# A change to a kernel

A Trainium2 kernel in raw Bass. Each change is traced through the code before it is run; then its result is given, and at the end why.

## The inputs

The reference program's inputs, by name, type and shape:

~~~text
L0_attn_x: float32 [4, 1024, 128]
L0_attn_Wq: float32 [128, 1024]
L0_attn_bq: float32 [1024]
L0_attn_Wk: float32 [128, 1024]
L0_attn_bk: float32 [1024]
L0_attn_Wv: float32 [128, 1024]
L0_attn_bv: float32 [1024]
L0_attn_Wo: float32 [1024, 128]
L0_attn_bo: float32 [128]
L0_ffn_gate_w: float32 [8, 128]
L0_ffn_expert_bias: float32 [8]
L0_ffn_w_up: float32 [8, 512, 128]
L0_ffn_w_down: float32 [8, 128, 512]
~~~

## The kernel

This version passes the check below. Parts that the changes do not touch are left out, as marked.

~~~python
from contextlib import ExitStack
import numpy as np
import concourse.bass as bass
from concourse import mybir
P = 128
B, T, D = 4, 1024, 128
NTOK = B * T
NTILE = NTOK // P
TPB = 4
BLK = TPB * P
NBLK = NTOK // BLK
E, I, TOPK = 8, 512, 2
CH = I // P
PAIR = 2
NP = CH // PAIR
NPB = E * NP
H, DH = 16, 64
HD = H * DH
NHP = HD // P
VZ = DH + 1
UPB = T // BLK
LN_EPS, GATE_EPS, DEN_EPS = 1e-5, 1e-6, 1e-6
# ... lines 23 to 25 left out
ALU = mybir.AluOpType
ACT = mybir.ActivationFunctionType
AX_X = mybir.AxisListType.X
RMAX = bass.bass_isa.ReduceOp.max
CORE = 2.0 ** -23
ONE = 2.0 ** 14
FEATURE = 2.0 ** -19
BIAS_ONE = 2.0 ** 11
XSCALE = 4096.0
W_UP, W_DOWN, W_QKV, W_OUT = range(4)
def constants():
# ... lines 37 to 39 left out
    trig_rows = np.concatenate([np.tile(cos, (DH, 1)), np.tile(sin, (DH, 1))], 0)
# ... lines 41 to 48 left out
    return {
# ... lines 50 to 54 left out
        "c_rank": np.tile(np.arange(E, 0, -1, dtype=f), (P, 1)),
    }
def at_least(eng, sem, value):
    if isinstance(value, int) and value <= 0:
        return
    eng.wait_ge(sem, value)
def build(nc, d):
    with ExitStack() as ctx:
        def sb(name, shape, dt=F32):
            return ctx.enter_context(nc.sbuf_tensor(name, shape, dt))
        def sem(name):
            return ctx.enter_context(nc.semaphore(name))
# ... lines 67 to 128 left out
        arena_c = sb("arena_c", [P, 6784])
        def carve(arena):
            at = [0]
            def take(n, dt=F32):
                words = n * mybir.dt.size(dt) // 4
                view = arena[:, at[0]:at[0] + words]
                at[0] += words
                assert at[0] <= arena.shape[1], at[0]
                return view if dt == F32 else view.bitcast(dt)
            return take
# ... lines 139 to 172 left out
        bank = [ctx.enter_context(nc.psum_tensor(f"bank{i}", [P, 2, BLK], F32)) for i in range(4)]
# ... lines 174 to 187 left out
        const_ready = sem("const_ready")
        first_stats, first_mean, first_var, first_rstd, first_norm, first_tr, first_hi, first_lo = (
            sem(f"first_{n}") for n in "stats mean var rstd norm tr hi lo".split())
        max_part, max_all = sem("max_part"), sem("max_all")
# ... lines 192 to 201 left out
        def ffn_sems(k):
            names = ("up_done gelu_done hi_act hi_dve lo_done down_done wb_mm wb_copied y_used "
                     "acc_done acc_tr fin_st fin_ag fin_var fin_rstd fin_z fin_sum fin_x").split()
            return {n: sem(f"{n}{k}") for n in names}
# ... lines 206 to 212 left out
        def give(eng, *sems):
            for s in sems:
                eng.sem_inc(s, 1)
        def wait_apart(eng, sem, value):
            eng.wait_ge(sem, value)
            eng.sem_inc(passed, 1)
        block = ctx.enter_context(nc.Block())
        def blk_cols(n):
            return bass.ds(n * BLK, BLK)
        def tile_of(t3, n, t):
            return t3[:, bass.ds(n * TPB + t, 1), :].rearrange("p a d -> p (a d)")
        def before(n):
            return nc.s_assert_within(n - 1, 0, NBLK - 2,
                                      skip_runtime_bounds_check_because="stands under If(n > 0)")
        def after(n):
            return nc.s_assert_within(n + 1, 1, NBLK - 1,
                                      skip_runtime_bounds_check_because="stands under If(n < NBLK - 1)")
        HALF = NTILE // 2
        TPI = 8
        def first_ln_stats(v, half):
            v.wait_ge(in_x[half], 16)
            for t in range(half * HALF, (half + 1) * HALF):
                i = nc.vector.bn_stats(first_st6[:, t, :], x_tok[:, t, :])
            i.then_inc(first_stats, 1)
            v.wait_ge(first_stats, half + 1)
            for t in range(half * HALF, (half + 1) * HALF):
                i = nc.vector.bn_aggr(first_mv[:, t, :], first_st6[:, t, :])
            i.then_inc(first_mean, 1)
            v.wait_ge(first_mean, half + 1)
            tiles = slice(half * HALF, (half + 1) * HALF)
            nc.vector.tensor_scalar(first_var4[:, tiles], first_mv[:, tiles, 1], LN_EPS, 4.0, ALU.add, ALU.mult
                                    ).then_inc(first_var, 1)
        def first_ln_power(g, half):
            g.wait_ge(first_var, half + 1)
            tiles = slice(half * HALF, (half + 1) * HALF)
            nc.gpsimd.tensor_tensor(first_rstdh[:, tiles], first_var4[:, tiles], minus_half[:, tiles], ALU.pow
                                    ).then_inc(first_rstd, 1)
        def first_ln_apply(v, half):
            v.wait_ge(first_rstd, half + 1)
            with v.Fori(half * HALF // TPI, (half + 1) * HALF // TPI) as i:
                for t in range(TPI):
                    tile = bass.ds(i * TPI + t, 1)
                    op = nc.vector.tensor_scalar(
                        xnh[:, tile, :].rearrange("p a d -> p (a d)"), x_tok[:, tile, :].rearrange("p a d -> p (a d)"),
                        first_mv[:, tile, 0:1].rearrange("p a s -> p (a s)"), first_rstdh[:, tile],
                        ALU.subtract, ALU.mult)
                    if t % TPB == TPB - 1:
                        op.then_inc(first_norm, 1)
        def first_transpose(pe):
            pe.wait_ge(in_const, 16 * len(small))
            for n in range(NBLK):
                pe.wait_ge(first_norm, n + 1)
                for t in range(TPB):
                    i = nc.tensor.transpose(ps_first[n][:, t * P:(t + 1) * P], xnh[:, n * TPB + t, :], ident[:])
                i.then_inc(first_tr, 1)
            for n in range(NBLK):
                pe.wait_ge(first_hi, n + 1)
                for t in range(TPB):
                    i = nc.tensor.matmul(ps_first[n][:, t * E:(t + 1) * E], first_xT32[n][:, t * P:(t + 1) * P],
                                         gate_sb[:], start=True, stop=True)
                i.then_inc(gate_mm, 1)
        def first_copy(act):
            for n in range(NBLK):
                act.wait_ge(first_tr, n + 1)
                nc.scalar.activation(first_xT32[n], ps_first[n], ACT.Copy, scale=XSCALE)
                nc.scalar.activation(xT_hi[:, n * BLK:(n + 1) * BLK], ps_first[n], ACT.Copy, scale=XSCALE
                                     ).then_inc(first_hi, 1)
        def first_low(g):
            for n in range(NBLK):
                g.wait_ge(first_hi, n + 1)
                cols = slice(n * BLK, (n + 1) * BLK)
                nc.gpsimd.tensor_tensor(xT_lo[:, cols], first_xT32[n], xT_hi[:, cols], ALU.subtract
                                        ).then_inc(first_lo, 1)
        def first_logits(v):
            for n in range(NBLK):
                v.wait_ge(gate_mm, n + 1)
                read_logits(v, n, ps_first[n], 2.0 / XSCALE)
        def read_logits(v, n, ps, scale=2.0):
            nc.vector.scalar_tensor_tensor(
                logits[:, bass.ds(n * TPB, TPB), :], ps[:, 0:TPB * E].rearrange("p (t e) -> p t e", t=TPB), scale,
                gbias[:].unsqueeze(1).to_broadcast([P, TPB, E]), ALU.mult, ALU.add).then_inc(gate_read, 1)
        def ln_stats(v, r, n):
            for t in range(TPB):
                i = nc.vector.bn_stats(st6[:, t, :], tile_of(x_tok, n, t))
            i.then_inc(ln_read, 1)
            wait_apart(v, ln_read, r * NBLK + n + 1)
            for t in range(TPB):
                i = nc.vector.bn_aggr(mv[:, t, :], st6[:, t, :])
            i.then_inc(ln_mean, 1)
            v.wait_ge(ln_mean, r * NBLK + n + 1)
            nc.vector.tensor_scalar(var4[:], mv[:, :, 1], LN_EPS, 4.0, ALU.add, ALU.mult).then_inc(ln_var, 1)
        def ln_power(g, r, n):
            g.wait_ge(ln_var, r * NBLK + n + 1)
            nc.gpsimd.tensor_tensor(rstdh[:], var4[:], minus_half[:, 0:TPB], ALU.pow).then_inc(ln_rstd, 1)
        def ln_apply(v, r, n):
            v.wait_ge(ln_rstd, r * NBLK + n + 1)
            v.wait_ge(ln_hi, r * NBLK + n + 1)
            for t in range(TPB):
                i = nc.vector.tensor_scalar(xn_new[:, t, :], tile_of(x_tok, n, t), mv[:, t, 0:1], rstdh[:, t:t + 1],
                                            ALU.subtract, ALU.mult)
            i.then_inc(ln_norm, 1)
        def ln_transpose(pe, r, n):
            pe.wait_ge(ln_norm, r * NBLK + n + 1)
            for t in range(TPB):
                i = nc.tensor.transpose(ps_tr[:, t * P:(t + 1) * P], xn_new[:, t, :], ident[:])
            i.then_inc(ln_tr, 1)
        def ln_copy(act, r, n):
            act.wait_ge(ln_lo, r * NBLK + n + 1)
            if r:
                act.wait_ge(gate_mm, NBLK + n)
            act.wait_ge(ln_tr, r * NBLK + n + 1)
            nc.scalar.activation(xT32[:], ps_tr, ACT.Copy).then_inc(ln_copied, 1)
            if r:
                nc.scalar.activation(xnh[:, bass.ds(n * TPB, TPB), :], xn_new[:], ACT.Copy)
            nc.scalar.activation(xT_hi[:, blk_cols(n)], ps_tr, ACT.Copy, scale=XSCALE).then_inc(ln_hi, 1)
        def ln_low(v, r, n):
            v.wait_ge(ln_hi, r * NBLK + n + 2)
            nc.vector.scalar_tensor_tensor(xT_lo[:, blk_cols(n)], xT32[:], XSCALE, xT_hi[:, blk_cols(n)],
                                           ALU.mult, ALU.subtract).then_inc(ln_lo, 1)
        def gate_product(pe, r, n):
            pe.wait_ge(ln_hi, r * NBLK + n + 2)
            for t in range(TPB):
                i = nc.tensor.matmul(ps_tr[:, t * E:(t + 1) * E], xT32[:, t * P:(t + 1) * P], gate_sb[:],
                                     start=True, stop=True)
            i.then_inc(gate_mm, 1)
        def gate_logits(v, r, n):
            v.wait_ge(gate_mm, r * NBLK + n + 1)
            read_logits(v, n, ps_tr)
        GATE_BLOCKS, GATE_UNITS = (2, 3), (5, 6)
        GATE_SLOTS = (0, 3, 6, 8, 10, 12)
        GATE_STEPS_OF_UNIT = (0, 2, 3, 4, 6, 7)
        assert GATE_BLOCKS[1] < NBLK // 2 <= GATE_UNITS[0]
        GATE_BEFORE = (0, 1, 3, 5, 7, 9, 11, 13, 15, 18, 20, 22)
        GATE_STEPS = 25
# ... lines 347 to 351 left out
            def then(ins):
                ins.then_inc(gate_step, 1)
                step[0] += 1
                v.wait_ge(gate_step, step[0])
            def col(c):
                return gcol[:, c, tiles]
            def wide(c):
                return col(c).unsqueeze(2).to_broadcast([P, HALF, E])
# ... lines 360 to 402 left out
        GATE_PIECES = 12
        def gating_exp(act, i):
            tiles = slice((i % 2) * HALF, (i % 2 + 1) * HALF)
            act.wait_ge(gate_in, i + 1)
            nc.scalar.activation(gw[:, tiles, :], gt[:, tiles, :], ACT.Exp).then_inc(gate_exp, 1)
        def gating_transpose(pe, i, q, ps):
            pe.wait_ge(sw_split, i + 1)
            at_least(pe, sw_copied, 2 * i + q)
            for t in range(8):
                tile = (i % 2) * HALF + q * 8 + t
                op = nc.tensor.transpose(ps.bitcast(BF16)[:, t * P:(t + 1) * P], sw3[:, tile, :], ident_b[:])
            op.then_inc(sw_tr, 1)
        def gating_copy(act, i, q, ps):
            at = ((i % 2) * HALF + q * 8) * P
            act.wait_ge(sw_tr, 2 * i + q + 1)
            nc.scalar.activation(sw3T[:, at:at + 8 * P], ps.bitcast(BF16), ACT.Copy).then_inc(sw_copied, 1)
        def only(eng, n, turn):
            return eng.If(n == turn)
        LAG = 3
        def up(pe, S, n, m):
            for c in range(PAIR):
                cols = slice((m * PAIR + c) * P, (m * PAIR + c + 1) * P)
                dst = ps_pre[m % 2][:, c, :]
                nc.tensor.matmul(dst, wup_hi[:, cols], xT_hi[:, blk_cols(n)], start=True, stop=False)
                nc.tensor.matmul(dst, wup_hi[:, cols], xT_lo[:, blk_cols(n)], start=False, stop=False)
                i = nc.tensor.matmul(dst, wup_lo[:, cols], xT_hi[:, blk_cols(n)], start=False, stop=True)
            i.then_inc(S["up_done"], 1)
        def down(pe, S, m):
            e, q = divmod(m, NP)
            for c in range(PAIR):
                w = m * PAIR + c
                hi, lo = (h[m % 4][:, c * BLK:(c + 1) * BLK] for h in (h_hi, h_lo))
                first, last = (q == 0 and c == 0), (q == NP - 1 and c == PAIR - 1)
                nc.tensor.matmul(ps_y[e % 2], wdn_hi[:, w, :], hi, start=first, stop=False)
                nc.tensor.matmul(ps_y[e % 2], wdn_hi[:, w, :], lo, start=False, stop=False)
                i = nc.tensor.matmul(ps_y[e % 2], wdn_lo[:, w, :], hi, start=False, stop=last)
            i.then_inc(S["down_done"], 1)
        def finish_transpose(pe, k, p):
            S = ffn[k]
            pe.wait_ge(S["acc_done"], (E - 1) * p + E)
            if k == 0:
                pe.wait_ge(ln_hi, p + 1)
            for t in range(TPB):
                i = nc.tensor.transpose(ps_tr[:, t * P:(t + 1) * P], acc[:, t * P:(t + 1) * P], ident[:])
            i.then_inc(S["acc_tr"], 1)
        def finish_stats(v, k, p):
            S = ffn[k]
            v.wait_ge(S["acc_tr"], p + 2)
            for t in range(TPB):
                i = nc.vector.bn_stats(fst6[:, t, :], ps_tr[:, t * P:(t + 1) * P])
            i.then_inc(S["fin_st"], 1)
            wait_apart(v, S["fin_st"], p + 1)
            for t in range(TPB):
                i = nc.vector.bn_aggr(fmv[:, t, :], fst6[:, t, :])
            i.then_inc(S["fin_ag"], 1)
            v.wait_ge(S["fin_ag"], p + 1)
            nc.vector.tensor_scalar(fvar4[:], fmv[:, :, 1], LN_EPS, 4.0, ALU.add, ALU.mult).then_inc(S["fin_var"], 1)
        def finish_apply(v, k, p):
            S = ffn[k]
            v.wait_ge(S["fin_rstd"], p + 1)
            for t in range(TPB):
                i = nc.vector.tensor_scalar(zt[:, t, :], ps_tr[:, t * P:(t + 1) * P], fmv[:, t, 0:1],
                                            frstdh[:, t:t + 1], ALU.subtract, ALU.mult)
            i.then_inc(S["fin_z"], 1)
        def finish_power(g, k, p):
            S = ffn[k]
            g.wait_ge(S["fin_var"], p + 1)
            nc.gpsimd.tensor_tensor(frstdh[:], fvar4[:], minus_half[:, 0:TPB], ALU.pow).then_inc(S["fin_rstd"], 1)
        def finish_sum(g, k, p):
            S = ffn[k]
            wait_apart(g, S["fin_z"], p + 1)
            tiles = bass.ds(p * TPB, TPB)
            nc.gpsimd.tensor_tensor(zt, zt, xnh[:, tiles, :], ALU.add).then_inc(S["fin_sum"], 1)
            wait_apart(g, S["fin_sum"], p + 1)
            nc.gpsimd.tensor_tensor(x_tok[:, tiles, :], x_tok[:, tiles, :], zt, ALU.add).then_inc(S["fin_x"], 1)
        def ffn_pe(pe, k):
            S = ffn[k]
            if k == 0:
                pe.wait_ge(w_up_ready, 1)
                pe.wait_ge(first_lo, NBLK)
            else:
                pe.wait_ge(ln_lo, NBLK + 2)
            for m in range(LAG):
                if m > 1:
                    pe.wait_ge(S["gelu_done"], m - 1)
                up(pe, S, 0, m)
            if k == 0:
                for q in range(2):
                    gating_transpose(pe, 0, q, ps_wb)
                pe.wait_ge(w_dn_ready, 1)
            else:
                pe.wait_ge(a["att_sum"], NBLK + 1)
            pe.wait_ge(sw_copied, 4 * k + 2)
            with pe.Fori(0, NBLK) as n:
                for m in range(NPB):
                    e = m // NP
                    if m % NP == 0:
                        pe.wait_ge(S["y_used"], E * n + e + 1)
                    pe.wait_ge(S["lo_done"], NPB * n + m + 1)
                    down(pe, S, m)
                    if m < NPB - LAG:
                        pe.wait_ge(S["gelu_done"], NPB * n + m + LAG - 1)
                        up(pe, S, n, m + LAG)
                    else:
                        with pe.If(n < NBLK - 1):
                            pe.wait_ge(S["gelu_done"], NPB * n + m + LAG - 1)
                            if m == NPB - LAG and k:
                                pe.wait_ge(ln_lo, NBLK + n + 3)
                            up(pe, S, after(n), m + LAG - NPB)
                    if m == 0:
                        with only(pe, n, GATE_BLOCKS[1] + 1):
                            pe.wait_ge(sw_copied, 4 * k + 4)
                    if m % NP == 0:
                        pe.wait_ge(S["wb_copied"], E * n + e + 1)
                        nc.tensor.matmul(ps_wb, pick[:, e, :], sw3T[:, blk_cols(n)], start=True, stop=True
                                         ).then_inc(S["wb_mm"], 1)
                    if m == 1:
                        with pe.If(n > 0):
                            finish_transpose(pe, k, before(n))
                    if m == 12 and k == 0:
                        with pe.If(n > 0):
                            pe.wait_ge(S["fin_z"], n)
                            ln_transpose(pe, 0, before(n))
                    if m == 12 and k:
                        with pe.If(n < 1):
                            ln_transpose(pe, 1, NBLK - 1)
                    if m == 14 and k:
                        with pe.If(n < 1):
                            gate_product(pe, 1, NBLK - 1)
                    if m in (14, 15):
                        with only(pe, n, GATE_BLOCKS[1]):
                            if k:
                                pe.wait_ge(S["fin_z"], GATE_BLOCKS[1])
                            else:
                                pe.wait_ge(ln_hi, GATE_BLOCKS[1] + 1)
                            gating_transpose(pe, 2 * k + 1, m - 14, ps_tr)
            if k:
                finish_transpose(pe, k, NBLK - 1)
        def ffn_act(act, k):
            S = ffn[k]
            def hidden(n, m):
                g = NPB * n + m
                act.wait_ge(S["up_done"], g + 1)
                at_least(act, S["lo_done"], g - 1)
                nc.scalar.activation(h32[m % 2], ps_pre[m % 2][:, :, :].rearrange("p c t -> p (c t)"), ACT.Gelu,
                                     scale=s_pre[:, 0:1]).then_inc(S["gelu_done"], 1)
                if m % 2 == 0:
                    act.wait_ge(S["gelu_done"], g + 1)
                    nc.scalar.activation(h_hi[m % 4], h32[m % 2], ACT.Copy, scale=s_h[:, 0:1]).then_inc(S["hi_act"], 1)
            for m in range(LAG):
                if m == LAG - 1 and k == 0:
                    for q in range(2):
                        gating_copy(act, 0, q, ps_wb)
                hidden(0, m)
            with act.Fori(0, NBLK) as n:
                for m in range(NPB):
# ... lines 559 to 569 left out
                    if m % NP == 0:
# ... lines 571 to 573 left out
                        nc.scalar.activation(wb_sb[e % 2], ps_wb, ACT.Copy, scale=s_y[:, 0:1]
                                             ).then_inc(S["wb_copied"], 1)
                    if m == 13 and k == 0:
                        with act.If(n > 0):
                            ln_copy(act, 0, before(n))
                    if m == 13 and k:
                        with act.If(n < 1):
                            ln_copy(act, 1, NBLK - 1)
        def ffn_dve(v, k):
            S = ffn[k]
            def split(n, m, credit=False):
                g = NPB * n + m
                src, hi, lo = h32[m % 2], h_hi[m % 4], h_lo[m % 4]
                if m % 2 == 0:
                    v.wait_ge(S["hi_act"], (NPB // 2) * n + m // 2 + 1)
                else:
                    v.wait_ge(S["gelu_done"], g + 1)
                    nc.vector.tensor_scalar(hi, src, s_h[:, 0:1], None, ALU.mult).then_inc(S["hi_dve"], 1)
                    v.wait_ge(S["hi_dve"], (NPB // 2) * n + m // 2 + 1)
                nc.vector.scalar_tensor_tensor(lo, src, s_h[:, 0:1], hi, ALU.mult, ALU.subtract
                                               ).then_inc(S["lo_done"], 1)
            def combine(n, e):
                v.wait_ge(S["wb_copied"], E * n + e + 2)
                if e == 0:
                    v.wait_ge(S["acc_tr"], n + 1)
                    dst = acc
                else:
                    v.wait_ge(S["acc_done"], (E - 1) * n + max(e - 2, 0) + 1)
                    dst = ytmp[e % 2]
                v.wait_ge(S["down_done"], NPB * n + NP * (e + 1))
                nc.vector.tensor_tensor(dst, ps_y[e % 2], wb_sb[e % 2], ALU.mult).then_inc(S["y_used"], 1)
            for m in range(LAG):
                split(0, m)
            with v.Fori(0, NBLK) as n:
                for m in range(NPB):
                    for turn in range(2):
                        if (turn, m) in ATT_SETUP_SLOTS and k == 0:
                            with only(v, n, turn):
                                attention_weights(v, ATT_SETUP_SLOTS.index((turn, m)))
                    if m == 15 and k:
                        with v.If(n < 1):
                            gate_logits(v, 1, NBLK - 1)
                    if m % 2 == 1:
                        combine(n, m // NP)
                    if m < NPB - LAG:
                        split(n, m + LAG)
                    else:
                        with v.If(n < NBLK - 1):
                            split(n + 1, m + LAG - NPB)
                    if m == 2:
                        with v.If(n > 0):
                            finish_stats(v, k, before(n))
                    if m == 4:
                        with v.If(n > 0):
                            finish_apply(v, k, before(n))
                    if m == 7 and k == 0:
                        with v.If(n > 0):
                            p = before(n)
                            v.wait_ge(S["fin_x"], p + 1)
                            ln_stats(v, 0, p)
                    if m == 9 and k == 0:
                        with v.If(n > 0):
                            ln_apply(v, 0, before(n))
                    if m == 15 and k == 0:
                        with v.If(n > 0):
                            ln_low(v, 0, before(n))
                    if m in (7, 9, 14) and k:
                        with v.If(n < 1):
                            if m == 7:
                                v.wait_ge(a["att_x"], NBLK)
                            {7: ln_stats, 9: ln_apply, 14: ln_low}[m](v, 1, NBLK - 1)
                    if m in GATE_SLOTS:
                        for part, turn in enumerate(GATE_BLOCKS):
                            with only(v, n, turn):
                                gating(v, 2 * k + 1, part * len(GATE_SLOTS) + GATE_SLOTS.index(m))
            if k:
                finish_stats(v, k, NBLK - 1)
                finish_apply(v, k, NBLK - 1)
        def ffn_pool(g, k):
            S = ffn[k]
            def add(n, e):
                g.wait_ge(S["y_used"], E * n + e + 3)
                if e > 1:
                    g.wait_ge(S["acc_done"], (E - 1) * n + e)
                nc.gpsimd.tensor_tensor(acc, acc, ytmp[e % 2], ALU.add).then_inc(S["acc_done"], 1)
            with g.Fori(0, NBLK) as n:
                for e in range(E):
                    if e == 4 and k == 0:
                        with g.If(n > 0):
                            ln_power(g, 0, before(n))
                    if e == 4 and k:
                        with g.If(n < 1):
                            ln_power(g, 1, NBLK - 1)
                    if e:
                        add(n, e)
                    if e == 3 and k == 0:
                        with g.If(n < 1):
                            reduce_largest(g, 2, 9, 2)
                    if e == 1:
                        with g.If(n > 0):
                            finish_power(g, k, before(n))
                    if e == 2:
                        with g.If(n > 0):
                            finish_sum(g, k, before(n))
            finish_power(g, k, NBLK - 1)
            if k:
                finish_sum(g, k, NBLK - 1)
        def last_step(n):
            return NHP * n + NHP - 1
        def three(dst, lhs, rhs, first, last):
            nc.tensor.matmul(dst, lhs[0], rhs[0], start=first, stop=False, skip_group_check=True)
            nc.tensor.matmul(dst, lhs[0], rhs[1], start=False, stop=False, skip_group_check=True)
            return nc.tensor.matmul(dst, lhs[1], rhs[0], start=False, stop=last, skip_group_check=True)
        def project_q(pe, n, hp, s, js=range(3)):
            xs = (xT_hi[:, blk_cols(n)], xT_lo[:, blk_cols(n)])
            for j in js:
                if j == 0:
                    at_least(pe, a["k_trig_done"], s)
                elif j == 1:
                    at_least(pe, a["v_lo_done"], s)
                else:
                    pe.wait_ge(a["q_evac"], 3 * s + 1)
                dst = ps_pj[(5 * hp + j) % 2]
                if j < 2:
                    w = tuple(w[:, 2 * hp + j, :, :].rearrange("p g f -> p (g f)") for w in (wq_hi, wq_lo))
                else:
                    w = tuple(w[:, hp * P:(hp + 1) * P] for w in (wk_hi, wk_lo))
                three(dst, w, xs, True, True).then_inc(a["pq_done"], 1)
        def project_tok(pe, n, hp, s, j):
            pe.wait_ge(a["q_evac"], 3 * s + 2 + j)
            dst = ps_pj[(5 * hp + 3 + j) % 2]
            feats = slice(hp * P, (hp + 1) * P)
            w = tuple(w[:, feats] for w in ((wk_hi, wk_lo), (wv_hi, wv_lo))[j])
            for c in range(TPB):
                cols = bass.ds(n * BLK + c * P, P)
                to = dst[:, c * P:(c + 1) * P]
                nc.tensor.matmul(to, bias_one[0:2, :], bias_rows[:, j, feats], start=True, stop=False,
                                 skip_group_check=True)
                i = three(to, (xT_hi[:, cols], xT_lo[:, cols]), w, False, True)
            i.then_inc(a[("pk_done", "pv_done")[j]], 1)
        def attention_pe(pe):
            pe.wait_ge(w_att_ready, 1)
            pe.wait_ge(ln_lo, 2)
            pe.wait_ge(ffn[0]["y_used"], E * NBLK + 2)
            project_q(pe, 0, 0, 0)
            finish_transpose(pe, 0, NBLK - 1)
            project_tok(pe, 0, 0, 0, 0)
            project_tok(pe, 0, 0, 0, 1)
            def transpose_out(s):
                pe.wait_ge(a["o_lo_done"], s + 2)
                pe.wait_ge(a["o_hi_done"], s + 1)
                half = ps_tr.bitcast(F16)
                for part, src in enumerate((o_hi, o_lo)):
                    for c in range(TPB):
                        at = part * BLK + c * P
                        i = nc.tensor.transpose(half[:, at:at + P], src[:, c * P:(c + 1) * P], ident_h[:])
                i.then_inc(a["otr_done"], 1)
            def project_out(hp, s):
                pe.wait_ge(a["ot_copied"], s + 1)
                for c in range(TPB):
                    o_t = tuple(oT[:, part * BLK + c * P:part * BLK + (c + 1) * P] for part in range(2))
                    i = three(ps_op[:, c * P:(c + 1) * P], o_t, (wo_hi[:, hp, :], wo_lo[:, hp, :]),
                              hp == 0 and c == 0, hp == NHP - 1 and c == TPB - 1)
                i.then_inc(a["op_done"], 1)
            def step_body(n, hp):
# ... lines 739 to 827 left out
            def relu_q(hp, s, js):
                act.wait_ge(a["q_trig_done"], s)
                for j in js:
                    act.wait_ge(a["pq_done"], 3 * s + j + 1)
                    dst = q_relu[j] if j < 2 else k_relu
                    bias = bq_kept[:, 2 * hp + j:2 * hp + j + 1] if j < 2 else bkT_kept[:, hp:hp + 1]
                    nc.scalar.activation(dst, ps_pj[(5 * hp + j) % 2], ACT.Relu, bias=bias, scale=FEATURE
                                         ).then_inc(a["q_evac"], 1)
            def high(dst, src, ready, value, done, scale=1.0):
                act.wait_ge(ready, value)
                nc.scalar.activation(dst, src, ACT.Copy, scale=scale).then_inc(done, 1)
            def k_high(s):
                high(k_hi, k_trig, a["k_trig_done"], s + 1, a["k_hi_done"])
            def v_high(hp, s):
                high(v_hi[:, :, 0:DH], ps_pj[(5 * hp + 4) % 2].rearrange("p (c f) -> p c f", f=DH),
                     a["pv_done"], s + 1, a["v_hi_done"], FEATURE)
            def q_high(s):
                high(q_hi, arena_a[:, 0:2 * BLK], a["q_trig_done"], s + 1, a["q_hi_done"])
            def copy_out(s):
                act.wait_ge(a["otr_done"], s + 1)
                nc.scalar.activation(oT, ps_tr.bitcast(F16), ACT.Copy).then_inc(a["ot_copied"], 1)
            def ahead(n, hp, do):
                if hp < NHP - 1:
                    do(hp + 1)
                else:
                    with act.If(n < NBLK - 1):
                        do(0)
# ... lines 855 to 893 left out
            def k_features(u, hp, s):
                keys = ps_pj[(5 * hp + 3) % 2].rearrange("p (c f) -> p c f", f=DH)
                to = k_trig.rearrange("p (c g f) -> p c g f", g=2, f=DH)
                wait_apart(v, a["pk_done"], s + 1)
                for g in range(2):
                    trig = trig_cols[:, g, bass.ds(u * TPB * 2, TPB * 2)].unsqueeze(2).to_broadcast([P, TPB * 2, DH])
                    i = nc.vector.scalar_tensor_tensor(to[:, :, g, :], keys, 0.0, trig, ALU.max, ALU.mult)
                i.then_inc(a["k_trig_done"], 1)
            def k_low(s):
                v.wait_ge(a["k_hi_done"], s + 1)
                nc.vector.tensor_tensor(k_lo, k_trig, k_hi, ALU.subtract).then_inc(a["k_lo_done"], 1)
            def v_low(hp, s):
                v.wait_ge(a["v_hi_done"], s + 1)
                nc.vector.scalar_tensor_tensor(
                    v_lo[:, :, 0:DH], ps_pj[(5 * hp + 4) % 2].rearrange("p (c f) -> p c f", f=DH), FEATURE,
                    v_hi[:, :, 0:DH], ALU.mult, ALU.subtract).then_inc(a["v_lo_done"], 1)
            def ahead(n, u, hp, do):
                if hp < NHP - 1:
                    do(u, hp + 1)
                else:
                    with v.If(n < NBLK - 1):
                        do(1 - u, 0)
# ... lines 916 to 989 left out
        def add_attention(v, n):
            x = x_tok[:, bass.ds(n * TPB, TPB), :].rearrange("p t d -> p (t d)")
            v.wait_ge(a["op_done"], NHP * n + NHP)
            nc.vector.scalar_tensor_tensor(x, ps_op, s_att[:, 0:1], x, ALU.mult, ALU.add).then_inc(a["att_sum"], 1)
        def attention_pool(g):
            def trig_q(u, s):
                at_least(g, a["q_lo_done"], s)
                wait_apart(g, a["q_evac"], 3 * s + 2)
                for h in range(2):
                    i = nc.gpsimd.tensor_tensor(q_trig[h], q_relu[h], trig_rows[:, bass.ds(u * BLK, BLK)], ALU.mult)
                i.then_inc(a["q_trig_done"], 1)
            def add_bias(p):
                wait_apart(g, a["att_sum"], p + 2)
                x = x_tok[:, bass.ds(p * TPB, TPB), :]
                nc.gpsimd.tensor_tensor(x, x, bo_row[:].unsqueeze(1).to_broadcast([P, TPB, D]), ALU.add
                                        ).then_inc(a["att_x"], 1)
            g.wait_ge(in_tab, 16 * TABLES)
            trig_q(0, 0)
            finish_sum(g, 0, NBLK - 1)
            with g.Fori(0, B) as b:
                with g.Fori(0, UPB) as u:
                    n = b * UPB + u
                    for hp in range(NHP):
                        s = NHP * n + hp
                        g.wait_ge(a["q_hi_done"], s + 1)
                        nc.gpsimd.tensor_tensor(q_lo, arena_a[:, 0:2 * BLK], q_hi, ALU.subtract
                                                ).then_inc(a["q_lo_done"], 1)
                        g.wait_ge(a["s_hi_done"], s + 1)
                        nc.gpsimd.tensor_tensor(s_lo, s_pref, s_hi, ALU.subtract).then_inc(a["s_lo_done"], 1)
                        if hp < NHP - 1:
                            trig_q(u, s + 1)
                        else:
                            with g.If(n < NBLK - 1):
                                trig_q(1 - u, s + 1)
                        g.wait_ge(a["o_hi_done"], s + 1)
                        nc.gpsimd.tensor_tensor(o_lo, o32.rearrange("p c h f -> p (c h f)"), o_hi, ALU.subtract
                                                ).then_inc(a["o_lo_done"], 1)
                        if hp == 0:
                            with g.If(n > 0):
                                add_bias(before(n))
                        if hp == 1:
                            with g.If(n > 0):
                                ln_power(g, 1, before(n))
                            with g.If(n < 1):
                                ln_power(g, 0, NBLK - 1)
            add_bias(NBLK - 1)
        TINY = float(2.0 ** -99)
        def largest_of(v, col, src, last=False):
            i = nc.vector.tensor_reduce(largest[:, col:col + 1], src, AX_X, ALU.max, apply_absolute_value=True)
            if last:
                i.then_inc(max_part, 1)
        def reduce_largest(g, c0, c1, k):
            g.wait_ge(max_part, k + 1)
            nc.gpsimd.partition_all_reduce(largest_all[:, c0:c1], largest[:, c0:c1], P, RMAX).then_inc(max_all, 1)
        chain = [0]
        def link(v, ins):
            ins.then_inc(scale_step, 1)
            chain[0] += 1
            v.wait_ge(scale_step, chain[0])
        def power_of_two(v, col, src):
            at = slice(col, col + 1)
            link(v, nc.vector.tensor_scalar(s_tmp[:, 0:1], src, TINY, None, ALU.max))
            link(v, nc.vector.tensor_scalar(pow2[:, at].bitcast(I32), s_tmp[:, 0:1].bitcast(I32), 0x7F800000, None,
                                            ALU.bitwise_and))
            link(v, nc.vector.reciprocal(rpow2[:, at], pow2[:, at]))
            link(v, nc.vector.tensor_scalar(s_w[:, at], rpow2[:, at], 2.0 ** 14, None, ALU.mult))
        flat_dn_hi, flat_dn_lo = (w[:].rearrange("p c d -> p (c d)") for w in (wdn_hi, wdn_lo))
        def scale_up(v):
            v.wait_ge(max_all, 1)
            power_of_two(v, W_UP, largest_all[:, 0:1])
            link(v, nc.vector.tensor_scalar(s_pre[:], pow2[:, W_UP:W_UP + 1], 2.0 ** -25, None, ALU.mult))
            nc.vector.tensor_scalar(s_h[:], rpow2[:, W_UP:W_UP + 1], 2.0 ** 7, None, ALU.mult).then_inc(scale_ready, 1)
        def scale_down(v):
            v.wait_ge(max_all, 2)
            power_of_two(v, W_DOWN, largest_all[:, 1:2])
            link(v, nc.vector.tensor_scalar(s_tmp[:, 1:2], pow2[:, W_DOWN:W_DOWN + 1], 2.0 ** -21, None, ALU.mult))
            nc.vector.tensor_tensor(s_y[:], s_tmp[:, 1:2], pow2[:, W_UP:W_UP + 1], ALU.mult).then_inc(scale_ready, 1)
        def expert_weights_high(act):
            for k, (hi, raw, col) in enumerate(((wup_hi[:], arena_a[:], W_UP), (flat_dn_hi, arena_b[:], W_DOWN))):
                act.wait_ge(scale_ready, k + 1)
                nc.scalar.activation(hi, raw, ACT.Copy, scale=s_w[:, col:col + 1]).then_inc(split_hi, 1)
        def expert_weights_low(v, col):
            hi, lo, raw, ready = ((wup_hi[:], wup_lo[:], arena_a[:], w_up_ready),
                                  (flat_dn_hi, flat_dn_lo, arena_b[:], w_dn_ready))[col]
            v.wait_ge(split_hi, col + 1)
            nc.vector.scalar_tensor_tensor(lo, raw, s_w[:, col:col + 1], hi, ALU.mult, ALU.subtract).then_inc(ready, 1)
        ATT_SETUP_SLOTS = ((0, 0), (0, 2), (0, 4), (0, 6), (0, 10), (0, 12), (0, 14),
                           (1, 0), (1, 6), (1, 8), (1, 10), (1, 12))
        LINKS, LINKS_BEFORE = 10, (0, 0, 0, 0, 0, 16, 17, 18, 19, 20, 22, 27, 31)
        def attention_weights(v, j):
            chain[0] = LINKS + LINKS_BEFORE[j]
            raw = [arena_a[:, i * HD:(i + 1) * HD] for i in range(4)]
            s_qkvw, s_outw = s_w[:, W_QKV:W_QKV + 1], s_w[:, W_OUT:W_OUT + 1]
            def both(hi, lo, src, scale):
                link(v, nc.vector.tensor_scalar(hi, src, scale, None, ALU.mult))
                return nc.vector.scalar_tensor_tensor(lo, src, scale, hi, ALU.mult, ALU.subtract)
            if j < 4:
                if j == 0:
                    v.wait_ge(in_att, 16 * 4)
                    v.wait_ge(in_tab, 16 * TABLES)
                    for col, bias in enumerate((bv_row, bk_row, bq_sb), 5):
                        largest_of(v, col, bias[:])
                largest_of(v, (2, 3, 4, 8)[j], raw[j], last=(j == 3))
            elif j == 4:
                v.wait_ge(max_all, 3)
                link(v, nc.vector.tensor_reduce(s_tmp[:, 1:2], largest_all[:, 2:8], AX_X, ALU.max))
                power_of_two(v, W_QKV, s_tmp[:, 1:2])
                power_of_two(v, W_OUT, largest_all[:, 8:9])
                link(v, nc.vector.tensor_scalar(s_feature[:], rpow2[:, W_QKV:W_QKV + 1], 2.0 ** 6, None, ALU.mult))
                link(v, nc.vector.tensor_scalar(bq_kept[:], bq_sb[:], s_feature[:, 0:1], None, ALU.mult))
                link(v, nc.vector.tensor_scalar(bkT_kept[:], bkT_sb[:], s_feature[:, 0:1], None, ALU.mult))
                link(v, nc.vector.tensor_tensor(s_eps[:], s_feature[:], s_feature[:], ALU.mult))
                link(v, nc.vector.tensor_scalar(s_eps[:], s_eps[:], DEN_EPS * CORE, 2.0 ** -100, ALU.mult, ALU.max))
                link(v, nc.vector.tensor_scalar(s_tmp[:, 1:2], pow2[:, W_OUT:W_OUT + 1], 2.0 ** -20, None, ALU.mult))
                link(v, nc.vector.tensor_tensor(s_att[:], s_tmp[:, 1:2], pow2[:, W_QKV:W_QKV + 1], ALU.mult))
            elif j < 7:
                g = j - 5
                both(wq_hi[:, :, g, :], wq_lo[:, :, g, :], raw[0].rearrange("p (h f) -> p h f", h=H), s_qkvw)
            elif j < 9:
                hi, lo = ((wk_hi, wk_lo), (wv_hi, wv_lo))[j - 7]
                both(hi[:], lo[:], raw[j - 6], s_qkvw)
            elif j == 9:
                link(v, both(wo_hi[:].rearrange("p n d -> p (n d)"), wo_lo[:].rearrange("p n d -> p (n d)"), raw[3], s_outw))
            else:
                link(v, nc.vector.tensor_tensor(part_row[:, 0:1], s_qkvw, ident[:, 1:2], ALU.mult))
                link(v, nc.vector.tensor_tensor(part_row[:, 1:2], ident[:, 0:1], ident[:, 1:2], ALU.subtract))
                i = j - 10
                bias = (bk_row, bv_row)[i]
                link(v, nc.vector.tensor_scalar(bias_part, bias[:], s_qkvw, None, ALU.mult))
                link(v, nc.vector.tensor_scalar(bias[:], bias[:], part_row[:, 0:1], None, ALU.mult))
                rows = nc.vector.scalar_tensor_tensor(bias_rows[:, i, :], bias_part[0:2, :], part_row[0:2, 1:2],
                                                      bias[0:2, :], ALU.mult, ALU.add)
                if i:
                    rows.then_inc(w_att_ready, 1)
                else:
                    link(v, rows)
            assert chain[0] == LINKS + LINKS_BEFORE[j + 1], (j, chain[0])
        small = ((ident[:], d["c_ident"]), (gate_sb[:], d["gate_w"]), (pick32, d["c_pick"]), (rank[:], d["c_rank"]),
                 (gbias[:], d["gbias"].partition_broadcast(P)))
        tables = ((bk_row[:], d["bk"].partition_broadcast(P)), (bv_row[:], d["bv"].partition_broadcast(P)),
                  (bo_row[:], d["bo"].partition_broadcast(P)), (bq_sb[:], d["bq2"]), (bkT_sb[:], d["bkT"]),
                  (trig_rows[:], d["c_trig_rows"]), (trig_cols[:].rearrange("p g t -> p (g t)"), d["c_trig_cols"]),
                  (decay[:], d["c_decay"]))
        TABLES = len(tables)
        @block.sync
        def _(sp):
            x = d["x"].rearrange("(t p) d -> p t d", p=P)
            for half in range(2):
                tiles = slice(half * HALF, (half + 1) * HALF)
                sp.dma_start(x_tok[:, tiles, :], x[:, tiles, :]).then_inc(in_x[half], 16)
            sp.dma_start(arena_a[:], d["w_up"]).then_inc(in_up, 16)
            sp.dma_start(arena_b[:], d["w_down"]).then_inc(in_dn, 16)
            for dst, src in tables:
                sp.dma_start(dst, src).then_inc(in_tab, 16)
            sp.wait_ge(w_up_ready, 1)
            for j, name in enumerate(("wq", "wk", "wv", "wo")):
                sp.dma_start(arena_a[:, j * HD:(j + 1) * HD], d[name]).then_inc(in_att, 16)
            with sp.Fori(0, NBLK) as n:
                sp.wait_ge(ffn[1]["fin_x"], n + 1)
                rows = d["out"].rearrange("(t p) d -> p t d", p=P)
                sp.dma_start(rows[:, bass.ds(n * TPB, TPB), :], x_tok[:, bass.ds(n * TPB, TPB), :]).then_inc(out_done, 16)
            sp.wait_ge(out_done, 16 * NBLK)
        @block.scalar
        def _(act):
            for dst, src in small:
                act.dma_start(dst, src).then_inc(in_const, 16)
            give(act, ln_hi, *(S["wb_copied"] for S in ffn))
            first_copy(act)
            expert_weights_high(act)
            gating_exp(act, 0)
            ffn_act(act, 0)
            attention_act(act)
            ffn_act(act, 1)
        @block.gpsimd
        def _(g):
            give(g, a["s_lo_done"], a["o_lo_done"], *(S["acc_done"] for S in ffn))
            nc.gpsimd.memset(minus_half[:], -0.5)
            nc.gpsimd.memset(bias_one[:], BIAS_ONE)
            nc.gpsimd.memset(pick[:], 0.0)
            nc.gpsimd.memset(sw3[:], 0.0).then_inc(zeroed, 1)
            g.wait_ge(zeroed, 1)
            first_ln_power(g, 0)
            first_ln_power(g, 1)
            reduce_largest(g, 0, 1, 0)
            first_low(g)
            reduce_largest(g, 1, 2, 1)
            ffn_pool(g, 0)
            attention_pool(g)
            ffn_pool(g, 1)
        @block.vector
        def _(v):
            give(v, ln_lo, *(S["y_used"] for S in ffn * 2), a["s_ready"], a["o32_done"], a["att_sum"])
            first_ln_stats(v, 0)
            first_ln_stats(v, 1)
            first_ln_apply(v, 0)
            first_ln_apply(v, 1)
            v.wait_ge(in_up, 16)
            largest_of(v, 0, arena_a[:], last=True)
            scale_up(v)
            v.wait_ge(in_dn, 16)
            largest_of(v, 1, arena_b[:], last=True)
            v.wait_ge(in_const, 16 * len(small))
            v.wait_ge(zeroed, 1)
            nc.vector.tensor_copy(ident_h[:], ident[:])
            nc.vector.tensor_copy(ident_b[:], ident[:])
            nc.vector.tensor_copy(pick[0:SPLIT3 * E].rearrange("p e q -> p (e q)"), pick32).then_inc(const_ready, 1)
            first_logits(v)
            scale_down(v)
            expert_weights_low(v, W_UP)
            for j in range(GATE_PIECES):
                gating(v, 0, j)
            expert_weights_low(v, W_DOWN)
            assert chain[0] == LINKS
            ffn_dve(v, 0)
            attention_dve(v)
            ffn_dve(v, 1)
        @block.tensor
        def _(pe):
            give(pe, *(S["acc_tr"] for S in ffn))
            first_transpose(pe)
            pe.wait_ge(const_ready, 1)
            pe.wait_ge(gate_read, NBLK)
            ffn_pe(pe, 0)
            attention_pe(pe)
            ffn_pe(pe, 1)
_ORDER = ("x", "wq", "wk", "wv", "wo", "bq2", "bkT", "bk", "bv", "bo", "gate_w", "gbias", "w_up", "w_down")
def kernel(L0_attn_x, L0_attn_Wq, L0_attn_bq, L0_attn_Wk, L0_attn_bk, L0_attn_Wv, L0_attn_bv, L0_attn_Wo, L0_attn_bo,
           L0_ffn_gate_w, L0_ffn_expert_bias, L0_ffn_w_up, L0_ffn_w_down):
    import concourse.bacc as bacc
    from concourse.bass_utils import run_bass_kernel_spmd
    bq = np.asarray(L0_attn_bq).reshape(H, DH).T
    arrays = {
        "x": np.asarray(L0_attn_x).reshape(NTOK, D),
        "wq": L0_attn_Wq, "wk": L0_attn_Wk, "wv": L0_attn_Wv,
        "wo": np.asarray(L0_attn_Wo).reshape(NHP, P, D).transpose(1, 0, 2).reshape(P, NHP * D),
        "bq2": np.concatenate([bq, bq], 0),
        "bkT": np.asarray(L0_attn_bk).reshape(NHP, P).T,
        "bk": L0_attn_bk, "bv": L0_attn_bv, "bo": L0_attn_bo,
        "gate_w": np.asarray(L0_ffn_gate_w).T,
        "gbias": L0_ffn_expert_bias,
        "w_up": np.asarray(L0_ffn_w_up).transpose(2, 0, 1).reshape(D, E * I),
        "w_down": np.asarray(L0_ffn_w_down).reshape(E, D, CH, P).transpose(3, 0, 2, 1).reshape(P, E * CH * D),
        **constants(),
    }
    arrays["c_trig_cols"] = arrays["c_trig_cols"].reshape(P, 4 * T // P)
    arrays = {n: np.ascontiguousarray(v) for n, v in arrays.items()}
    nc = bacc.Bacc("TRN2", target_bir_lowering=False, num_devices=1)
    d = {n: nc.dram_tensor(f"in_{n}", v.shape, mybir.dt.from_np(v.dtype), kind="ExternalInput").ap()
         for n, v in arrays.items()}
    d["out"] = nc.dram_tensor("out_x", (NTOK, D), F32, kind="ExternalOutput").ap()
# ... lines 1240 to 1243 left out
~~~

## The check

Each version is built for the chip and then run in the instruction-level simulator with its race detector on. The run must end, and the outputs must be finite and agree with the reference within bounds. A version can fail by a data race, a semaphore race, a deadlock, NaN or inf, wrong values, a read of memory that it has not written, or a refusal by the build. The simulator fills memory that was never written with NaN and refuses most reads of bytes that still belong to an earlier tile.

## Change 1, to the kernel above

~~~diff
--- before.py
+++ after.py
@@ -277,8 +277,8 @@
                 nc.scalar.activation(first_xT32[n], ps_first[n], ACT.Copy, scale=XSCALE)
                 nc.scalar.activation(xT_hi[:, n * BLK:(n + 1) * BLK], ps_first[n], ACT.Copy, scale=XSCALE
                                      ).then_inc(first_hi, 1)
-        def first_low(g):
-            for n in range(NBLK):
+        def first_low(g, blocks):
+            for n in blocks:
                 g.wait_ge(first_hi, n + 1)
                 cols = slice(n * BLK, (n + 1) * BLK)
                 nc.gpsimd.tensor_tensor(xT_lo[:, cols], first_xT32[n], xT_hi[:, cols], ALU.subtract
@@ -666,7 +666,7 @@
                             ln_power(g, 1, NBLK - 1)
                     if e:
                         add(n, e)
-                    if e == 3 and k == 0:
+                    if e == 4 and k == 0:
                         with g.If(n < 1):
                             reduce_largest(g, 2, 9, 2)
                     if e == 1:
@@ -1073,8 +1073,8 @@
                                   (flat_dn_hi, flat_dn_lo, arena_b[:], w_dn_ready))[col]
             v.wait_ge(split_hi, col + 1)
             nc.vector.scalar_tensor_tensor(lo, raw, s_w[:, col:col + 1], hi, ALU.mult, ALU.subtract).then_inc(ready, 1)
-        ATT_SETUP_SLOTS = ((0, 0), (0, 2), (0, 4), (0, 6), (0, 10), (0, 12), (0, 14),
-                           (1, 0), (1, 6), (1, 8), (1, 10), (1, 12))
+        ATT_SETUP_SLOTS = ((0, 2), (0, 4), (0, 6), (0, 8), (0, 12), (0, 14),
+                           (1, 0), (1, 6), (1, 8), (1, 10), (1, 12), (1, 14))
         LINKS, LINKS_BEFORE = 10, (0, 0, 0, 0, 0, 16, 17, 18, 19, 20, 22, 27, 31)
         def attention_weights(v, j):
             chain[0] = LINKS + LINKS_BEFORE[j]
@@ -1171,8 +1171,9 @@
             first_ln_power(g, 0)
             first_ln_power(g, 1)
             reduce_largest(g, 0, 1, 0)
-            first_low(g)
+            first_low(g, range(NBLK // 2))
             reduce_largest(g, 1, 2, 1)
+            first_low(g, range(NBLK // 2, NBLK))
             ffn_pool(g, 0)
             attention_pool(g)
             ffn_pool(g, 1)
~~~

### Trace

1. Hunks in order.
   - `first_low(g, blocks)` takes its block list as a parameter. It touches `first_hi`, `first_xT32`, `xT_hi`, `xT_lo` and `first_lo`.
   - In `ffn_pool`, `reduce_largest(g, 2, 9, 2)` moves from `e == 3` to `e == 4`. It touches `max_part`, `max_all`, `largest` and `largest_all`.
   - `ATT_SETUP_SLOTS` has new (turn, m) pairs for the twelve `attention_weights` pieces. It touches `scale_step`, `max_part`, `max_all`, `arena_a`, the attention weights and `w_att_ready`.
   - In the Pool block, `first_low` is cut in two around `reduce_largest(g, 1, 2, 1)`.

2. Sizes: NTOK = 4096, BLK = 512, so NBLK = 8, and NPB = 8 * 2 = 16. The halves are blocks 0..3 and 4..7. Every block is visited once and in order, so `first_lo` still ends at 8. No other call of `first_low` is printed, so the new parameter leaves no stale caller.

3. Can the cut deadlock the start? Pool after block 3 waits `max_part` >= 2.
   - That increment is the Vector `largest_of(v, 1, arena_b[:], last=True)`, which follows `scale_up(v)` (it needs `max_all` 1, already raised by Pool's earlier reduce) and `v.wait_ge(in_dn, 16)`, a DMA that waits on nothing.
   - Pool's blocks 0..3 need `first_hi` 1..4. ACT raises it after `first_tr`, which PE raises after `first_norm`, which comes from the Vector `first_ln_apply`, ahead of every `max_all` wait.
   - Blocks 4..7 need `first_hi` 5..8 from the same chain, and none of it waits on `max_all` 2 or `first_lo`. The first waiter on `first_lo` is `pe.wait_ge(first_lo, NBLK)` in `ffn_pe`.
   No cycle appears.

4. Which ordering did the old position give? Before the change, `max_all` = 2 came after all eight subtractions in the Pool queue. Now it comes after four. `scale_down(v)` waits `max_all` 2 and raises `scale_ready` to 2. What can now overlap blocks 4..7 on Vector and ACT is:
   - Vector writes of `s_y`, `s_tmp`, `pow2`, `rpow2`, `s_w`, `wup_lo`, the gating buffers and `wdn_lo`;
   - ACT writes of `wdn_hi` and `gw`.
   Pool reads `first_xT32[4..7]` and `xT_hi`, and writes `xT_lo`. By name none of these coincide. `first_xT32` holds 8 * 512 * 4 = 16 KiB per partition, and its placement is in the left-out allocation lines. `take` hands out successive words, so views of one carve are disjoint, but two carves of the same arena would overlap. Whether it shares bytes with the gating or weight buffers cannot be settled from the printed lines.

5. Later reuse of those bytes: `h32` is written by ACT only after `up_done`. PE issues the first `up` only after `first_lo` >= 8, so every write of `h32`, `h_hi`, `h_lo`, `acc` and `ytmp` follows the last Pool read through that wait. The `sw3T` write by `gating_copy` needs `sw_tr`, and `gating_transpose` stands after the first `up` calls. PE's own reads of `first_xT32` end in `gate_mm` = 8, which `first_logits` awaits. Those stay closed.

6. Pool neighbours. The partition reduce between blocks 3 and 4 reads `largest[:, 1:2]` and writes `largest_all[:, 1:2]`. The Trainium skill's GPSIMD page warns that cores can run ahead between consecutive Pool instructions when one reads partitions another core wrote. Neither `xT_lo` nor `first_xT32` is touched by the reduce, and `largest` comes from Vector behind `max_part`. No Pool-to-Pool dependency is formed.

7. New slots by hand. Block 0: j0 at m=2, j1 at 4, j2 at 6, j3 at 8, j4 at 12, j5 at 14. Block 1: j6 at 0, j7 at 6, j8 at 8, j9 at 10, j10 at 12, j11 at 14. That is twelve distinct pairs, visited in ascending j, matching the thirteen entries of `LINKS_BEFORE`. `chain[0]` is set from j, so the `scale_step` waits follow the real increments: 10 before j4, 26 after it, 27, 28, 29, 30 after j8, 32 after j9, 37 after j10 and 41 after j11. Each j is traced once.

8. Does the moved reduce meet its data? In block 0, Pool at e=4 skips `ln_power` and runs `add(0, 4)`, waiting `y_used` >= 7. Vector gave 2 at the start, so 7 needs five combines, the fifth being `combine(0, 4)` at m=9. The j3 piece at m=8 raises `max_part` to 3 before that, so the reduce wait is met by then. Its inputs are columns 5, 6 and 7 (j0), and 2, 3, 4 and 8 (j0..j3). VectorE is strict FIFO by the Trainium skill, and the last reduction carries the increment.

9. Can Vector's wait at j4 close a cycle? At m=12 Vector waits `max_all` >= 3. Pool needs `add(0, 1)` to `add(0, 4)`, fed by combines at m=3, 5, 7 and 9, all earlier in the Vector queue.
   - The m=11 combine (e=5) waits `acc_done` >= 4: the given 1 plus adds 1, 2 and 3. Pool does these before the reduce.
   - After the reduce Pool goes to `add(0, 5)`, needing y_used 8 from m=11, already issued.
   - At m=13, combine e=6 waits `acc_done` 5, from add 4, ahead of the reduce.
   PE's `lo_done` waits for m up to 14 are supplied by `split(0, 14)` at m=11. `split(0, 15)` at m=12 follows j4, and nothing Pool needs for the reduce depends on it. `combine(0, 4)` needs `down_done` 10, thus splits through m=9, issued at m=6. No cycle.

10. Loading of raw weights: j0 waits `in_att` 64 and `in_tab` 16 * 8. SP issues both after `w_up_ready`, raised before `ffn_dve`. The raw-weight reads of `arena_a` end at j9 (m=10, block 1). `ident` reads in j10 and j11 conflict with no writer.

11. Do the late pieces cross the block-1 layer norm? At n=1, `ln_stats` is at m=7, `ln_apply` at m=9 and `ln_low` at m=15. The setup pieces j10 and j11 write `bias_part`, `part_row`, `bk_row`, `bv_row` and `bias_rows`. The home of `bias_part` is not printed, so an alias with a layer-norm temporary cannot be checked. By name they are disjoint. j11 raises `w_att_ready` at m=14, and the only printed waiter, `attention_pe`, comes after the whole FFN. Gating pieces run on turns 2 and 3, so they meet no setup piece.

12. Weighing. The counts, slot order and waits are consistent, and a hang is excluded on the printed paths. The riskiest new access is Pool's reading of `first_xT32[4..7]` while Vector and ACT go past `max_all` = 2. Reuse for the FFN hidden buffers is closed by `pe.wait_ge(first_lo, NBLK)`; an unseen alias with gating or expert weight buffers would still make a data race. The forecast is a pass, with a race as the remaining risk.

Verdict before the run: it passes the check (chance of passing: 79 in 100).

### Result

The version passed the check.

## Why change 1 passed

A near version failed with a data race:

~~~text
RaceCondition: Single-core race (core 0)
WRITE(arena_c) without proper synchronization with prior op READ(arena_c) which is Pool instruction #22, but this WRITE is only synchronized with Pool instructions through #20.
Prior Instruction I-1068 :  PL TensorTensor wait:S[first_hi]>=5 out=[dt.float16@xT_lo_set+2048:[[4096, 128], [1, 512]]] in=[dt.float32@arena_c_set+2048:[[6784, 128], [1, 512]], dt.float16@xT_hi_set+2048:[[4096, 128], [1, 512]]] op=AluOpType.subtract  update:S[first_lo]++1
[cut]
~~~

From that version to this one:

~~~diff
--- before.py
+++ after.py
@@ -480,5 +480,5 @@
             if k == 0:
                 pe.wait_ge(w_up_ready, 1)
-                pe.wait_ge(first_lo, 1)
+                pe.wait_ge(first_lo, NBLK)
             else:
                 pe.wait_ge(ln_lo, NBLK + 2)
@@ -491,5 +491,4 @@
                     gating_transpose(pe, 0, q, ps_wb)
                 pe.wait_ge(w_dn_ready, 1)
-                pe.wait_ge(first_lo, NBLK)
             else:
                 pe.wait_ge(a["att_sum"], NBLK + 1)
~~~

The riskiest point is the tail of `first_low`. Blocks 4 to 7 now run on Pool after `reduce_largest(g, 1, 2, 1)`, so `max_all` = 2, and the `w_up_ready` that follows through `scale_down` and `expert_weights_low`, no longer imply that Pool has finished reading `first_xT32[4]` to `first_xT32[7]`. In the old order they did.

`pe.wait_ge(first_lo, NBLK)` in `ffn_pe` keeps it right. It stands before the first `up`, and ACT writes the hidden buffers only after `act.wait_ge(S["up_done"], g + 1)`. So all eight subtractions precede those writes.

The near version waits there only for `first_lo` 1 and puts the full wait after the first three `up` calls and `gating_transpose`. Its message names the read: Pool `TensorTensor`, `wait:S[first_hi]>=5`, `arena_c_set+2048`, which is block 4. A write to `arena_c` is ordered only through Pool #20, while that read is #22. The part of the message shown does not name the writer; it is likely an ACT write from an early `hidden(0, m)`, let through by `up_done` before the full wait.

The rule, from the message, is that a write must be ordered after the earlier read of the same bytes. The full wait ahead of the first `up` on PE, carried on to ACT by `up_done`, supplies that here.

On a chip. No chip run of this version is shown, and a pass in the simulator leaves that open.

The trace in hindsight. The forecast was right, and step 5 decided it: it names `first_lo` >= 8 ahead of the first `up`, hence ahead of every hidden-buffer write.

Step 10 is false in part. It says of `in_att` and `in_tab` that "SP issues both after `w_up_ready`". The `tables` loop, which raises `in_tab`, stands before `sp.wait_ge(w_up_ready, 1)`; only the four `in_att` loads follow it. The conclusion is unaffected.

Steps 4 and 11 left aliases open because allocations are left out. The message shows that `first_xT32[4]` lies in `arena_c`. The pass reports no race with gating, expert-weight or `bias_part` writes, in the simulator only.

The slot, chain and `acc_done` counts of steps 7 to 9 recount correctly.

To carry over. When part of a loop of reads is moved behind an instruction whose semaphore used to imply that the whole loop was done, check that each later writer of the reused bytes is still ordered after the loop's last read, here by a wait on the loop's own final count that stands before the first step that lets the writer go.
